# A change to a kernel

A Trainium2 kernel in Tile for eight cores. Each change is traced through the code before it is run; then its result is given, and at the end why.

## The inputs

From the reference program:

~~~python
kernel_name = 'mk_seq_preln_d1_jaxref_r4_b1bb38'
~~~

The reference program's inputs, by name, type and shape, before any split over the cores:

~~~text
L0_attn_q_x: bfloat16 [4, 2048, 256]
L0_attn_ln1_w: bfloat16 [256]
L0_attn_ln1_b: bfloat16 [256]
L0_attn_wq: bfloat16 [256, 256]
L0_attn_bq: bfloat16 [256]
L0_attn_wk: bfloat16 [256, 256]
L0_attn_bk: bfloat16 [256]
L0_attn_wv: bfloat16 [256, 256]
L0_attn_bv: bfloat16 [256]
L0_attn_wo: bfloat16 [256, 256]
L0_attn_bo: bfloat16 [256]
L0_attn_ln2_w: bfloat16 [256]
L0_attn_ln2_b: bfloat16 [256]
L0_attn_fc_w: bfloat16 [256, 1024]
L0_attn_fc_b: bfloat16 [1024]
L0_attn_proj_w: bfloat16 [1024, 256]
L0_attn_proj_b: bfloat16 [256]
L0_ffn_gate_w: bfloat16 [8, 256]
L0_ffn_gate_b: bfloat16 [8]
L0_ffn_expert_w: bfloat16 [8, 256, 256]
L0_ffn_expert_b: bfloat16 [8, 256]
~~~

## The kernel

This version passes the check below.

~~~python
import numpy as np
import concourse.bass as bass
from concourse import mybir
BF = mybir.dt.bfloat16
F32 = mybir.dt.float32
U32 = mybir.dt.uint32
ALU = mybir.AluOpType
ACTF = mybir.ActivationFunctionType
AX = mybir.AxisListType
PE = mybir.EngineType.PE
NB = 4
NR = 8
TOK = 256
EPS = 1e-5
BIG = float(2.0 ** 120)
def input_shard_spec():
    return {"L0_attn_q_x": (None, ("core_a", "core_b", "hbm"), None)}
def _pattern():
    pat = np.zeros((128, 2, 8), np.float32)
    for p in range(128):
        b = p % 32 - 16
        if 0 <= b < 8:
            pat[p, 1, b] = 1.0
            pat[p, 0, :] = -BIG
            pat[p, 0, b] = 0.0
    return pat
def kernel(tc, ins, outs):
    nc = tc.nc
    g = {k.replace("L0_", ""): v for k, v in ins.items()}
    x_d = g["attn_q_x"]
    out_d = outs[0]
    V, S, P, T = nc.vector, nc.scalar, nc.gpsimd, nc.tensor
    ident_d = nc.inline_tensor(np.eye(128, dtype=np.float32), name="ident_c")
    pat_d = nc.inline_tensor(_pattern().reshape(128, 16), name="pat_c")
    fT_dram = [nc.dram_tensor(f"fT_s{b}", [4, 128, TOK], BF) for b in range(NB)]
    v_dram = [nc.dram_tensor(f"v_s{b}", [16, 8, 32, 17], BF) for b in range(NB)]
    a_dram = [nc.dram_tensor(f"a_s{b}", [16, 8, 32, 16], BF) for b in range(NB)]
    with (
        tc.sbuf_pool(name="const", bufs=1) as cp,
        tc.sbuf_pool(name="work", bufs=3) as wp,
        tc.sbuf_pool(name="keep", bufs=1) as kp,
        tc.psum_pool(name="ps", bufs=8) as pp,
    ):
        def psum(dt=F32):
            return pp.tile([128, 512 if dt == F32 else 1024], dt, name="ps", tag="ps")
        Y = nc.sync
        xs = [kp.tile([128, 2, 256], BF, name=f"x{b}") for b in range(NB)]
        def load_x(b):
            Y.dma_start(out=xs[b][:], in_=x_d[b, :, :].rearrange("(p t) d -> p t d", t=2))
        identf = cp.tile([128, 128], F32, name="identf")
        pat32 = cp.tile([128, 2, 8], F32, name="pat32")
        wq_s = cp.tile([128, 2, 3, 256], BF, name="wqkv_raw")
        def col(eng, name, k):
            t = cp.tile([128, k], BF, name=name + "_col")
            eng.dma_start(out=t[:], in_=g[name][:].rearrange("(k p) -> p k", p=128))
            return t
        load_x(0)
        S.dma_start(out=pat32[:], in_=pat_d[:, :].rearrange("p (a b) -> p a b", a=2))
        ln1w = col(P, "attn_ln1_w", 2)
        S.dma_start(out=identf[:], in_=ident_d[:, :])
        S.dma_start(out=wq_s[:, :, 0, :], in_=g["attn_wq"][:, :].rearrange("(k p) n -> p k n", p=128))
        load_x(1)
        S.dma_start(out=wq_s[:, :, 1, :], in_=g["attn_wk"][:, :].rearrange("(k p) n -> p k n", p=128))
        ln1b = col(P, "attn_ln1_b", 2)
        Y.dma_start(out=wq_s[:, :, 2, :], in_=g["attn_wv"][:, :].rearrange("(k p) n -> p k n", p=128))
        load_x(2)
        brow = cp.tile([1, 3, 256], BF, name="brow")
        for i, n in enumerate(("bq", "bk", "bv")):
            Y.dma_start(out=brow[:, i, :], in_=g["attn_" + n][:].unsqueeze(0))
        load_x(3)
        pb_bc = cp.tile([128, 256], BF, name="pb_bc")
        P.dma_start(out=pb_bc[:], in_=g["attn_proj_b"][:].partition_broadcast(128))
        wo = cp.tile([128, 2, 256], BF, name="wo")
        Y.dma_start(out=wo[:], in_=g["attn_wo"][:, :].rearrange("(k p) n -> p k n", p=128))
        bo = cp.tile([128, 256], BF, name="bo")
        V.memset(bo[:], 0.0)
        Y.dma_start(out=bo[0:1, :], in_=g["attn_bo"][:].unsqueeze(0))
        ln2w = col(P, "attn_ln2_w", 2)
        ln2b = col(P, "attn_ln2_b", 2)
        fcb = col(P, "attn_fc_b", 8)
        fc_raw = cp.tile([128, 2, 1024], BF, name="fc_raw")
        Y.dma_start(out=fc_raw[:], in_=g["attn_fc_w"][:, :].rearrange("(k p) n -> p k n", p=128))
        pj = cp.tile([128, 8, 256], BF, name="pj")
        ew = cp.tile([128, 8, 2, 256], BF, name="ew_raw")
        gw = cp.tile([8, 256], BF, name="gw")
        gb = cp.tile([1, 8], BF, name="gb")
        eb = cp.tile([128, 8, 256], BF, name="eb")
        P.memset(eb[:], 0.0)
        def late_loads():
            Y.dma_start(out=pj[:], in_=g["attn_proj_w"][:, :].rearrange("(k p) n -> p k n", p=128))
            Y.dma_start(out=gw[:], in_=g["ffn_gate_w"][:, :])
            Y.dma_start(out=gb[:], in_=g["ffn_gate_b"][:].unsqueeze(0))
            Y.dma_start(out=eb[0:1], in_=g["ffn_expert_b"][:, :].unsqueeze(0))
            Y.dma_start(out=ew[:], in_=g["ffn_expert_w"][:, :, :].rearrange("e (k p) d -> p e k d", p=128))
        ones_row = cp.tile([128, 256], BF, name="ones_row")
        V.memset(ones_row[:], 0.0)
        V.memset(ones_row[0:1, :], 1.0)
        ones32 = cp.tile([1, 128], F32, name="ones32")
        V.memset(ones32[:], 1.0)
        neg1 = cp.tile([128, 1], F32, name="neg1")
        V.memset(neg1[:], -1.0)
        expo = cp.tile([128, 4], F32, name="expo")
        V.memset(expo[:, 0:2], -0.5)
        V.memset(expo[:, 2:4], 0.5)
        pat = cp.tile([128, 2, 8], BF, name="pat")
        V.tensor_copy(out=pat[:], in_=pat32[:])
        ident = cp.tile([128, 128], BF, name="ident")
        V.tensor_copy(out=ident[:], in_=identf[:])
        ln1w32 = cp.tile([128, 2], F32, name="ln1w32")
        V.tensor_copy(out=ln1w32[:], in_=ln1w[:])
        QK = [kp.tile([128, 2, 16, 64], BF, name=f"QK{b}") for b in range(NB)]
        vs = [kp.tile([128, 16, 2, 17], BF, name=f"v{b}") for b in range(NB)]
        def fill_pattern(b, eng):
            for i in range(2):
                eng.tensor_copy(
                    out=QK[b][:, i, :, :].rearrange("p h (n a) -> p h n a", n=8),
                    in_=pat[:, i, :].unsqueeze(1).unsqueeze(3).to_broadcast([128, 16, 8, 8]),
                )
            eng.memset(vs[b][:, :, :, 16:17], 1.0)
        wqkv = cp.tile([128, 2, 3, 256], BF, name="wqkv")
        brow2 = cp.tile([128, 3, 256], BF, name="brow2")
        V.memset(brow2[:], 0.0)
        def scale_w(i):
            for k in range(2):
                if i < 1:
                    V.tensor_scalar(out=wqkv[:, k, i], in0=wq_s[:, k, i], scalar1=ln1w32[:, k : k + 1], scalar2=None, op0=ALU.mult)
                else:
                    S.activation(out=wqkv[:, k, i], in_=wq_s[:, k, i], func=ACTF.Copy, scale=ln1w32[:, k : k + 1])
        def brows():
            for i in range(3):
                ps = psum()
                T.matmul(ps[0:1, 0:256], lhsT=ln1b[:, 0:1], rhs=wq_s[:, 0, i, :], start=True, stop=False)
                T.matmul(ps[0:1, 0:256], lhsT=ln1b[:, 1:2], rhs=wq_s[:, 1, i, :], start=False, stop=True)
                V.scalar_tensor_tensor(
                    out=brow2[0:1, i, :], in0=ps[0:1, 0:256], scalar=1.0 if i < 2 else 0.0, in1=brow[:, i, :],
                    op0=ALU.add, op1=ALU.add)
        fcw = cp.tile([128, 2, 1024], BF, name="fcw")
        fcb2 = cp.tile([128, 8], F32, name="fcb2")
        ewT = cp.tile([128, 2, 8, 256], BF, name="ewT")
        gwT = cp.tile([128, 2, 8], F32, name="gwT")
        gb256 = cp.tile([1, 8], F32, name="gb256")
        ln2w32 = cp.tile([128, 2], F32, name="ln2w32")
        def setup_fc():
            V.tensor_copy(out=ln2w32[:], in_=ln2w[:])
            for k in range(2):
                V.tensor_scalar(out=fcw[:, k], in0=fc_raw[:, k], scalar1=ln2w32[:, k : k + 1], scalar2=None, op0=ALU.mult)
            ps = psum()
            for m in range(8):
                for k in range(2):
                    T.matmul(ps[:, m : m + 1], lhsT=fc_raw[:, k, m * 128 : (m + 1) * 128], rhs=ln2b[:, k : k + 1],
                             start=(k == 0), stop=(k == 1))
            yield
            V.tensor_tensor(out=fcb2[:], in0=ps[:, 0:8], in1=fcb[:], op=ALU.add)
            ps = psum(BF)
            for k in range(2):
                T.transpose(ps[:, k * 8 : (k + 1) * 8], gw[:, k * 128 : (k + 1) * 128], ident[0:8, 0:8])
            yield
            V.tensor_copy(out=gwT[:].rearrange("p k e -> p (k e)"), in_=ps[:, 0:16])
            V.tensor_scalar(out=gb256[:], in0=gb[:], scalar1=float(TOK), scalar2=None, op0=ALU.mult)
        def setup_ew(e2):
            ps = psum(BF)
            pv = ps[:].rearrange("p (e k o) -> p e k o", e=2, k=2)
            for e in range(2):
                for ok in range(2):
                    for dk in range(2):
                        T.transpose(pv[:, e, dk, ok * 128 : (ok + 1) * 128],
                                    ew[:, e2 * 2 + e, ok, dk * 128 : (dk + 1) * 128], ident[:])
                yield
            S.copy(out=ewT[:, :, e2 * 2 : e2 * 2 + 2, :].rearrange("p k e o -> p e k o"), in_=pv)
        def stats(src, tag):
            st = wp.tile([128, 2, 6], F32, name="st", tag=tag + "st")
            mv = wp.tile([128, 2, 2], F32, name="mv", tag=tag + "mv", bufs=4)
            for t in range(2):
                V.bn_stats(out=st[:, t, :], in_=src[:, t, :])
            for t in range(2):
                V.bn_aggr(out=mv[:, t, :], in_=st[:, t, :])
            return mv
        def rstd(mv, tag, two=False):
            n = 2 if two else 1
            u = wp.tile([128, n, 2], F32, name="u", tag=tag + "u")
            r = wp.tile([128, n, 2], F32, name="r", tag=tag, bufs=4)
            if two:
                w = wp.tile([128, 2], F32, name="w", tag=tag + "w")
                V.tensor_scalar(out=u[:, 0, :], in0=mv[:, :, 1], scalar1=1.0 + EPS, scalar2=EPS * EPS, op0=ALU.mult, op1=ALU.add)
                V.tensor_scalar(out=w[:], in0=mv[:, :, 1], scalar1=EPS, scalar2=None, op0=ALU.add)
                V.reciprocal(out=w[:], in_=w[:])
                V.tensor_tensor(out=u[:, 1, :], in0=u[:, 0, :], in1=w[:], op=ALU.mult)
            else:
                V.tensor_scalar(out=u[:, 0, :], in0=mv[:, :, 1], scalar1=EPS, scalar2=None, op0=ALU.add)
            P.tensor_tensor(out=r[:], in0=u[:], in1=expo[:, 0 : 2 * n].rearrange("p (a b) -> p a b", b=2), op=ALU.pow)
            return r
        def apply_ln(src, mv, r, z):
            for t in range(2):
                V.tensor_scalar(out=z[:, t, :], in0=src[:, t, :], scalar1=mv[:, t, 0:1], scalar2=r[:, 0, t : t + 1],
                                op0=ALU.subtract, op1=ALU.mult)
        def transp(zz):
            ps = psum(BF)
            pv = ps[:, 0:512].rearrange("p (k c) -> p k c", k=2)
            for t in range(2):
                for k in range(2):
                    T.transpose(pv[:, k, t * 128 : (t + 1) * 128], zz(t, k), ident[:])
            return pv
        def flat(t):
            return t[:].rearrange("p t n -> p (t n)")
        def batch(b):
            mv = stats(xs[b], "a")
            r12 = rstd(mv, "r12", True)
            yield
            if b == 0:
                scale_w(0)
                scale_w(1)
                scale_w(2)
            yield
            z = wp.tile([128, 2, 256], BF, name="z", tag="z", bufs=4)
            apply_ln(xs[b], mv, r12, z)
            yield
            ps = transp(lambda t, k: z[:, t, k * 128 : (k + 1) * 128])
            if b == 0:
                brows()
            yield
            zT = wp.tile([128, 2, 256], BF, name="zT", tag="zT")
            S.copy(out=zT[:], in_=ps)
            yield
            fT = wp.tile([128, 4, 256], BF, name="fT", tag="fT")
            def qk_mm(i):
                ps = psum()
                for m in range(2):
                    o = ps[:, m * 256 : (m + 1) * 256]
                    for k in range(2):
                        T.matmul(o, lhsT=wqkv[:, k, i, m * 128 : (m + 1) * 128],
                                 rhs=zT[:, k, :].rearrange("p (n j g) -> p j n g", n=8, j=4), start=(k == 0), stop=False)
                    T.matmul(o, lhsT=brow2[:, i, m * 128 : (m + 1) * 128], rhs=ones_row[:, 0:256], start=False, stop=True)
                return ps
            def qk_exp(ps):
                e = wp.tile([128, 512], BF, name="e", tag="e")
                S.activation(out=e[:], in_=ps[:], func=ACTF.Exp, bias=neg1[:])
                return e
            def qk_elu(i, e, ps):
                V.scalar_tensor_tensor(out=fT[:, 2 * i : 2 * i + 2, :].rearrange("p m c -> p (m c)"), in0=e[:], scalar=1.0,
                                       in1=ps[:], op0=ALU.min, op1=ALU.max)
            q_ps = qk_mm(0)
            yield
            e0 = qk_exp(q_ps)
            k_ps = qk_mm(1)
            yield
            qk_elu(0, e0, q_ps)
            e1 = qk_exp(k_ps)
            v_ps = psum()
            for t in range(2):
                o = v_ps[:, t * 256 : (t + 1) * 256]
                for k in range(2):
                    T.matmul(o, lhsT=zT[:, k, t * 128 : (t + 1) * 128], rhs=wqkv[:, k, 2, :], start=(k == 0), stop=False)
                T.matmul(o, lhsT=ones_row[:, 0:128], rhs=brow2[:, 2, :], start=False, stop=True)
            yield
            qk_elu(1, e1, k_ps)
            S.copy(out=vs[b][:, :, :, 0:16].rearrange("p h t e -> p t h e"),
                   in_=v_ps[:].rearrange("p (t h e) -> p t h e", t=2, h=16))
            yield
            Y.dma_start(out=fT_dram[b][:, :, :].rearrange("i p c -> p i c"), in_=fT[:])
            Y.dma_start(out=v_dram[b][:].rearrange("h (t n) s e -> (n s) (h t) e", t=2),
                        in_=vs[b][:].rearrange("p h t e -> p (h t) e"))
            for _ in range(DMA_W):
                yield
            for j in range(4):
                Y.dma_start(
                    out=QK[b][32 * j : 32 * j + 16].rearrange("d i h c -> d (i h) c"),
                    in_=fT_dram[b][:, :, j * 64 : (j + 1) * 64].rearrange("i (h d) c -> d (i h) c", d=16))
            Vg = wp.tile([128, 32, 17], BF, name="Vg", tag="Vg")
            Y.dma_start(out=Vg[:], in_=v_dram[b][:].rearrange("h n s e -> (h n) s e"))
            yield
            xr = kp.tile([128, 2, 256], BF, name=f"xr{b}")
            P.tensor_tensor(out=xr[:], in0=xs[b][:], in1=pb_bc[:].unsqueeze(1).to_broadcast([128, 2, 256]), op=ALU.add)
            for _ in range(DMA_W):
                yield
            A = wp.tile([128, 32, 16], BF, name="A", tag="A")
            sps, sms, ops = {}, {}, {}
            def stage1(js, i):
                for j in js:
                    sps[j * 2 + i] = psum()
                for gg in range(4):
                    c0 = i * 4 + gg
                    for j in js:
                        T.matmul(sps[j * 2 + i][:, gg * 128 : (gg + 1) * 128],
                                 lhsT=QK[b][32 * j : 32 * j + 24, 1].rearrange("p h (n a) -> p (h n) a", a=8)[:, :, c0],
                                 rhs=QK[b][32 * j : 32 * j + 24, 0].rearrange("p h (n a) -> p (h n) a", a=8)[:, :, c0], start=True, stop=True,
                                 tile_position=(32 * j, 0))
            def mask(js, i):
                for j in js:
                    u = j * 2 + i
                    sm = sms[u] = wp.tile([128, 512], BF, name="sm", tag="sm", bufs=8)
                    if u in (2, 3, 6):
                        V.tensor_scalar(out=sm[:], in0=sps[u][:], scalar1=0.0, scalar2=None, op0=ALU.max)
                    else:
                        S.activation(out=sm[:], in_=sps[u][:], func=ACTF.Relu)
            def stage2(js, i):
                for j in js:
                    u = j * 2 + i
                    if u // 4 not in ops:
                        ops[u // 4] = psum()
                    for gg in range(4):
                        gi = u * 4 + gg
                        T.matmul(ops[u // 4][:, (gi % 16) * 17 : (gi % 16) * 17 + 17],
                                 lhsT=sms[u][:, gg * 128 : (gg + 1) * 128], rhs=Vg[:, gi, :], start=True, stop=True)
            def norm(hf):
                ov = ops[hf][:, 0 : 16 * 17].rearrange("p (g e) -> p g e", e=17)
                dn = wp.tile([128, 16, 1], F32, name="dn", tag="dn")
                V.tensor_scalar(out=dn[:], in0=ov[:, :, 16:17], scalar1=1e-6, scalar2=None, op0=ALU.add)
                V.reciprocal(out=dn[:], in_=dn[:])
                V.tensor_tensor(out=A[:, hf * 16 : (hf + 1) * 16, :], in0=ov[:, :, 0:16],
                                in1=dn[:].to_broadcast([128, 16, 16]), op=ALU.mult)
            parts = [((0, 1), 0), ((0, 1), 1), ((2, 3), 0), ((2, 3), 1)]
            for i in range(7):
                if i < 4:
                    stage1(*parts[i])
                if 1 <= i < 5:
                    mask(*parts[i - 1])
                if 2 <= i < 6:
                    stage2(*parts[i - 2])
                if i == 4:
                    norm(0)
                if i == 6:
                    norm(1)
                yield
            Y.dma_start(out=a_dram[b][:].rearrange("h n s e -> (h n) s e"), in_=A[:])
            for _ in range(DMA_W):
                yield
            at = wp.tile([128, 2, 256], BF, name="at", tag="at")
            for t in range(2):
                Y.dma_start(out=at[:, t, :].rearrange("p (h e) -> p h e", h=16),
                            in_=a_dram[b][:, 4 * t : 4 * t + 4].rearrange("h n s e -> (n s) h e"))
            for _ in range(DMA_W):
                yield
            ps = transp(lambda t, k: at[:, t, k * 128 : (k + 1) * 128])
            yield
            tT = wp.tile([128, 2, 256], BF, name="tT", tag="tT")
            S.copy(out=tT[:], in_=ps)
            yield
            ps = psum()
            for t in range(2):
                o = ps[:, t * 256 : (t + 1) * 256]
                for k in range(2):
                    T.matmul(o, lhsT=tT[:, k, t * 128 : (t + 1) * 128], rhs=wo[:, k, :], start=(k == 0), stop=False)
                T.matmul(o, lhsT=ones_row[:, 0:128], rhs=bo[:], start=False, stop=True)
            yield
            xp = wp.tile([128, 2, 256], BF, name="xp", tag="xp")
            for t in range(2):
                V.scalar_tensor_tensor(out=xp[:, t, :], in0=z[:, t, :], scalar=r12[:, 1, t : t + 1],
                                       in1=ps[:, t * 256 : (t + 1) * 256], op0=ALU.mult, op1=ALU.add)
            mv = stats(xp, "b")
            r = rstd(mv, "r3")
            xs_ = wp.tile([128, 2, 256], BF, name="xs_", tag="xs_")
            P.tensor_tensor(out=xs_[:], in0=xp[:], in1=xr[:], op=ALU.add)
            yield
            yield
            hz = wp.tile([128, 2, 256], BF, name="hz", tag="hz")
            apply_ln(xp, mv, r, hz)
            yield
            ps = transp(lambda t, k: hz[:, t, k * 128 : (k + 1) * 128])
            yield
            hT = wp.tile([128, 2, 256], BF, name="hT", tag="hT")
            S.copy(out=hT[:], in_=ps)
            yield
            gl = wp.tile([128, 8, 256], BF, name="gl", tag="gl")
            fps = {}
            for m2 in range(5):
                if m2 < 4:
                    ps = fps[m2] = psum()
                    for mm in range(2):
                        m = m2 * 2 + mm
                        for k in range(2):
                            T.matmul(ps[:, mm * 256 : (mm + 1) * 256], lhsT=fcw[:, k, m * 128 : (m + 1) * 128], rhs=hT[:, k, :],
                                     start=(k == 0), stop=(k == 1))
                if m2 >= 1:
                    for mm in range(2):
                        m = m2 * 2 - 2 + mm
                        S.activation(out=gl[:, m, :], in_=fps[m2 - 1][:, mm * 256 : (mm + 1) * 256], func=ACTF.Gelu,
                                     bias=fcb2[:, m : m + 1])
                yield
            ps = psum()
            for t in range(2):
                for m in range(8):
                    T.matmul(ps[:, t * 256 : (t + 1) * 256], lhsT=gl[:, m, t * 128 : (t + 1) * 128], rhs=pj[:, m, :],
                             start=(m == 0), stop=(m == 7))
                yield
            x1 = kp.tile([128, 2, 256], BF, name=f"x1_{b}")
            V.tensor_tensor(out=flat(x1), in0=ps[:], in1=flat(xs_), op=ALU.add)
            mv = stats(x1, "c")
            r = rstd(mv, "r4")
            yield
            yield
            y = wp.tile([128, 2, 256], BF, name="y", tag="y")
            apply_ln(x1, mv, r, y)
            yield
            ps = transp(lambda t, k: y[:, t, k * 128 : (k + 1) * 128])
            yield
            ys = wp.tile([128, 2], F32, name="ys", tag="ys")
            yT = wp.tile([128, 2, 256], BF, name="yT", tag="yT", bufs=4)
            for k in range(2):
                S.activation(out=yT[:, k, :], in_=ps[:, k, :], func=ACTF.Copy, accum_out=ys[:, k : k + 1])
            yield
            ps = psum()
            for k in range(2):
                T.matmul(ps[0:1, 0:8], lhsT=ys[:, k : k + 1], rhs=gwT[:, k, :], start=(k == 0), stop=(k == 1))
            yield
            mine = wp.tile([1, 8], F32, name="mine", tag="mine")
            V.tensor_tensor(out=mine[:], in0=ps[0:1, 0:8], in1=gb256[:], op=ALU.add)
            send_gate(b, mine)
            for _ in range(GATE_W):
                yield
            ps = psum()
            T.matmul(ps[:, 0:64], lhsT=ones32[:], rhs=every[b][:].rearrange("p r e -> p (r e)"), start=True, stop=True)
            yield
            L = wp.tile([128, 8], F32, name="L", tag="L")
            V.tensor_reduce(out=L[:], in_=ps[:, 0:64].rearrange("p (r e) -> p e r", r=8), axis=AX.X, op=ALU.add)
            m8 = wp.tile([128, 8], F32, name="m8", tag="m8")
            V.max(out=m8[:], in_=L[:])
            ix = wp.tile([128, 8], U32, name="ix", tag="ix")
            V.max_index(out=ix[:], in_max=m8[:], in_values=L[:])
            d = wp.tile([128, 1], F32, name="d", tag="d")
            V.tensor_tensor(out=d[:], in0=m8[:, 0:1], in1=m8[:, 1:2], op=ALU.subtract)
            yield
            er = [nc.values_load(ix[0:1, r : r + 1], engines=[PE], min_val=0, max_val=7) for r in range(2)]
            th = wp.tile([128, 1], F32, name="th", tag="th")
            S.activation(out=th[:], in_=d[:], func=ACTF.Tanh, scale=0.5 / 2048.0)
            yield
            gt = wp.tile([128, 2], F32, name="gt", tag="gt")
            V.tensor_scalar(out=gt[:, 0:1], in0=th[:], scalar1=0.5, scalar2=0.5, op0=ALU.mult, op1=ALU.add)
            V.tensor_scalar(out=gt[:, 1:2], in0=th[:], scalar1=-0.5, scalar2=0.5, op0=ALU.mult, op1=ALU.add)
            gps = {}
            acc = x1
            for r in range(3):
                if r < 2:
                    ps = gps[r] = psum()
                    for t in range(2):
                        o = ps[:, t * 256 : (t + 1) * 256]
                        for k in range(2):
                            T.matmul(o, lhsT=yT[:, k, t * 128 : (t + 1) * 128],
                                     rhs=ewT[:, k, bass.ds(er[r], 1), :].rearrange("p e o -> p (e o)"),
                                     start=(k == 0), stop=False)
                        T.matmul(o, lhsT=ones_row[:, 0:128], rhs=eb[:, bass.ds(er[r], 1), :].rearrange("p e o -> p (e o)"),
                                 start=False, stop=True)
                if r >= 1:
                    G = wp.tile([128, 2, 256], BF, name="G", tag="G")
                    S.activation(out=flat(G), in_=gps[r - 1][:], func=ACTF.Gelu)
                    nx = wp.tile([128, 2, 256], BF, name="nx", tag=f"nx{r}")
                    V.scalar_tensor_tensor(out=flat(nx), in0=flat(G), scalar=gt[:, r - 1 : r], in1=flat(acc),
                                           op0=ALU.mult, op1=ALU.add)
                    acc = nx
                yield
            send_out(b, acc)
        def setup():
            yield from setup_fc()
            for e2 in range(4):
                yield from setup_ew(e2)
        DMA_W, GATE_W, LAG = 5, 6, 10
        every = [kp.tile([1, 8, 8], F32, name=f"ev{b}") for b in range(NB)]
        recv = [kp.tile([128, 8, 512], BF, name=f"rc{b}") for b in range(NB)]
        extra = {1: [lambda: fill_pattern(0, V)], 5: [lambda: fill_pattern(1, P)], 15: [lambda: fill_pattern(2, P)],
                 25: [lambda: fill_pattern(3, P)], 12: [late_loads]}
        ET = mybir.EngineType
        with (
            tc.collective(replica_groups=[list(range(8))], shared_outs=[e[:] for e in every] + [e[:] for e in recv], sems=8) as cc,
            tc.manual_schedule(engines={ET.PE, ET.Activation, ET.DVE, ET.Pool, ET.SP}),
        ):
            def send_gate(b, mine):
                n = cc.remote_dma_broadcast_einops(every[b][:], mine[:], remote_sem=cc.sems[b], repeat="R p e -> S p R e")
                cc.wait_inc(cc.sems[b], n, acquire=[every[b][:]])
            def send_out(b, acc):
                n = cc.remote_dma_broadcast_einops(recv[b][:], flat(acc), remote_sem=cc.sems[4 + b],
                                                   repeat="R p f -> S p R f")
                cc.wait_inc(cc.sems[4 + b], n, acquire=[recv[b][:]])
                Y.dma_start(out=out_d[b, :, :].rearrange("(r p t) d -> p r (t d)", r=8, p=128), in_=recv[b][:])
            work = [(LAG * b, batch(b)) for b in range(NB)] + [(24, setup())]
            slot = 0
            while work:
                for start, gen in list(work):
                    if slot >= start and next(gen, 0) == 0:
                        work.remove((start, gen))
                for f in extra.get(slot, ()):
                    f()
                slot += 1
~~~

## The check

Each version is built for the chip and then run in the instruction-level simulator with its race detector on. The run must end, and the outputs must be finite and agree with the reference within bounds. A version can fail by a data race, a semaphore race, a deadlock, NaN or inf, wrong values, a read of memory that it has not written, or a refusal by the build. The simulator fills memory that was never written with NaN and refuses most reads of bytes that still belong to an earlier tile. Tile gives a tile its slot at its first write; tiles of one tag take their slots in the order in which the code first writes them, while other ready work may be reordered; a deadlock over slots is found when the kernel is built. The race detector takes semaphore waits and drains, with what follows from them, as order. Queue order serves between TensorE's matmuls and transposes, except in the row-tile case below; on another engine it does not order a compute instruction's write after an earlier compute instruction's read, whatever the distance. It also counts as data races, when nothing orders them, two engines on one PSUM bank and 32-partition quadrant, reads included; two matmuls from different row tiles of one tiling mode into one bank and quadrant; and two Pool instructions in which different Q7 cores both read or both write the same 16 partitions, the cores being counted from each operand's start partition. A wait on an engine's compute instruction covers its earlier compute instructions. Most reads of SBUF or PSUM bytes last written under another tensor's name are refused, padding included.

## Change 1, to the kernel above

~~~diff
--- before.py
+++ after.py
@@ -452,7 +452,7 @@
             yield from setup_fc()
             for e2 in range(4):
                 yield from setup_ew(e2)
-        DMA_W, GATE_W, LAG = 5, 6, 10
+        DMA_W, GATE_W, LAG = 5, 6, 3
         every = [kp.tile([1, 8, 8], F32, name=f"ev{b}") for b in range(NB)]
         recv = [kp.tile([128, 8, 512], BF, name=f"rc{b}") for b in range(NB)]
         extra = {1: [lambda: fill_pattern(0, V)], 5: [lambda: fill_pattern(1, P)], 15: [lambda: fill_pattern(2, P)],
~~~

### Trace

1. The diff has one hunk: `LAG` goes from 10 to 3. It enters only `work = [(LAG * b, batch(b)) ...]`, so batches start at slots 0, 3, 6, 9 instead of 0, 10, 20, 30. `extra` (slots 1, 5, 12, 15, 25) and `setup()` (slot 24) stay fixed. Touched by this: the order of `QK`, `vs` and all `wp`/`ps` tag uses.

2. Call numbers in `batch`, counting `next` from 0: stats 0, `scale_w` 1, `z` 2, transpose 3, `zT` 4, q matmul 5, k matmul 6, v matmul 7, the `vs` copy 8. Call 9 issues the `fT_dram` and `v_dram` stores. Five yields follow, so the `QK` and `Vg` loads are in call 14. `xr` is call 15, the seven attention trips are calls 20 to 26, the `A` store 27, `at` loads 32, `xp` and `xs_` 40, `x1` 52, gate send 58, experts 67 to 69. Batch b runs call c in slot 3b + c.

3. PSUM: does the closer spacing exceed eight banks and make PE wait on itself? In slot 23 batch 0 holds two old `sps`, `ops[0]` and two new ones, five; its masks free two, then batch 1 takes two, five again. In slot 26 `norm(1)` of batch 0 frees `ops[1]`; batch 1 peaks at five and falls to three; batch 2 adds two; `setup_ew` adds one, six. Q and k tiles last two calls each, well under eight. No bank allocation needs a release that lies later in the code.

4. `Vg` has `bufs=3`, written in call 14 and last read in call 25. Batch 3 writes in slot 23, while batch 0 still reads in slot 25. Does the SP queue then block something batch 0 needs? Batch 0 through slot 25 uses `QK0`, `Vg0` and masks, whose loads went out in slot 14; batch 1's loads went out in slot 17. Nothing PE needs by then sits behind that DMA, so the wait resolves.

5. `xs_` has `bufs=3`, written in call 40 by Pool, read in call 52. Batch 3 writes in slot 49; batch 0 reads in slot 52. The batch 0 read needs `gl` and the `pj` matmuls of slots 50 and 51, none from Pool after slot 49. VectorE reaches batch 3's `hz` in slot 51, whose `r` pow is issued before `xs_` on Pool. No cycle. `z`, `r12`, `mv` and `yT` have four slots for four batches.

6. Setup order: `fcw`, `gwT` and `ewT` are built from slot 24 on; the first MLP matmul is batch 0's call 45. `late_loads` in slot 12 precedes them. `scale_w` in slot 1 and `brows` in slot 3 precede every QKV matmul. These close.

7. Is `vs[b]` complete when stored? The copy in call 8 writes only `vs[b][:, :, :, 0:16]`. Column 16 comes from `eng.memset(vs[b][:, :, :, 16:17], 1.0)` in `fill_pattern`. The store reads all 17: `in_=vs[b][:].rearrange("p h t e -> p (h t) e")`. Batch 0: store slot 9, fill slot 1. Batch 1: store slot 12, fill slot 5. Batch 2: store slot 6 + 9 = 15, fill slot 15, and the loop runs the generators before `extra`. Batch 3: store slot 18, fill slot 25. So for batches 2 and 3 the store is traced first, and the memset becomes a later write that must wait for the read.

8. What the store finds: `vs` is in the `keep` pool with its own name per batch, so no earlier tile owned those bytes; they were never written and hold NaN. NaN goes to `v_dram[2]`, `Vg`, then column 16 of `ops`, then `dn`, its reciprocal and `A`, so all of batch 2 after attention is NaN.

9. `QK`: batch 2 loads in slot 20, after its fill in slot 15, which closes. Batch 3 loads in slot 23, and `fill_pattern(3, P)` in slot 25 overwrites the feature rows with the pattern's zeros, before `stage1` in slot 29. That gives wrong scores, but later than the fault above.

10. Forecast: the unwritten ones-column is certain on every schedule and met first. The bytes are plain NaN fill rather than another tile's, so it should surface as NaN along batch 2, with a report as an unwritten read the nearest alternative.

Verdict before the run: it produces NaN or inf (chance of passing: 3 in 100).

### Result

The version read memory that it had not written, or went out of bounds.

~~~text
concourse.bass_interp.WorkerFailure: Worker process crashed during simulation: 1 (exit code 1), 2 (exit code 1), 3 (exit code 1), 4 (exit code 1), 5 (exit code 1), 6 (exit code 1), 7 (exit code 1), 8 (exit code 1)
Worker 1 raised RuntimeError: Attempt to read data for sbuf tensor v2_173 (id: 41) accessed memory that's partially uninitialized
(The other workers' errors are in this exception's `raised`, and on stderr.)
~~~

## Trying a fix

Step 7 found it: the message's tensor `v2_173` is `vs[2]`, stored in slot 15 before that slot's `fill_pattern(2, P)`. Batch 3 has the same slip there and, by step 9, in `QK[3]`. Both fills must precede their stores, so their fixed slots move with `LAG`.

~~~diff
--- before.py
+++ after.py
@@ -456,6 +456,6 @@
         every = [kp.tile([1, 8, 8], F32, name=f"ev{b}") for b in range(NB)]
         recv = [kp.tile([128, 8, 512], BF, name=f"rc{b}") for b in range(NB)]
-        extra = {1: [lambda: fill_pattern(0, V)], 5: [lambda: fill_pattern(1, P)], 15: [lambda: fill_pattern(2, P)],
-                 25: [lambda: fill_pattern(3, P)], 12: [late_loads]}
+        extra = {1: [lambda: fill_pattern(0, V)], 5: [lambda: fill_pattern(1, P)], 10: [lambda: fill_pattern(2, P)],
+                 13: [lambda: fill_pattern(3, P)], 12: [late_loads]}
         ET = mybir.EngineType
         with (
~~~

Fills in slots 10 and 13 precede the `vs` stores of slots 15 and 18 and the `QK` loads of slots 20 and 23. They write kept tiles, so no tag gains a tile, and Pool has already been given the last `r12` pow in slot 9. `Vg` and `xs_` outlive three batch starts, but their readers need nothing queued behind the waiting writes. PSUM stays under eight banks. Chance of passing: 88 in 100.

The patched version passed the check.

The pass confirms that fills in slots 10 and 13 end the unwritten read with `LAG` at 3, and that no slot cycle over `Vg` or `xs_` arose; the patched version was not run on a chip. The patch cures the fault, adds no wait beyond the needed order and keeps the whole change. It only advances two fills on Pool. The slots stay literals in `extra`, so a smaller `LAG` needs them recounted.

## Why change 1 failed

The deciding rule is the check's refusal of a read of unwritten memory; the order comes from the code, since Tile derives dependencies from the order traced and can only make a later memset follow the store. `LAG` 10 protected these lines: it put the two stores in slots 29 and 39, after the fills in 15 and 25. The reversed order would reach a chip too, and through `stage2` the column forms the denominator in `norm`.

The trace in hindsight. The trace's forecast named the right cause but missed the outcome. Step 7 decided it: its slots 15 against 15 and 18 against 25 recount correctly.

Step 8 is false in "NaN goes to `v_dram[2]`": the simulator refused the store's read, so nothing travelled on. Step 10 is false in "it should surface as NaN along batch 2": the read itself was refused, the alternative that step ranked second.

The result confirms batch 2 as met first. The `QK` overwrite of step 9 was not run to its effect; the patched version removes it, with the fill in slot 13 and the batch 3 load still in slot 23. Its pass also bears out steps 3 to 5: no slot deadlock at `LAG` 3.

To carry over. When a change shifts software-pipelined stages against work pinned to fixed slots, recompute for every batch whether each pinned write is still traced before its first reader, including a tail column that only the pinned write fills, and before any write, such as the `QK` load, whose data it would otherwise overwrite. Under this check, such a read of unwritten SBUF can be refused at the DMA itself, before any NaN spreads.
